# A change to a kernel

A Trainium2 kernel in raw Bass. Each change is traced through the code before it is run; then its result is given, and at the end why.

## The inputs

From the reference program:

~~~python
kernel_name = 'mk_perceiver_d2_seqx_r8_890e76'
~~~

The reference program's inputs, by name, type and shape:

~~~text
x: float32 [32, 64, 256]
ctx_512: float32 [32, 1601, 64]
L0_xattn_Wq: float32 [2048, 256]
L0_xattn_w_kc_q: float32 [16, 128, 192]
L0_xattn_w_kc_kv: float32 [16, 128, 64]
L0_xattn_W_qr: float32 [16, 192, 64]
L0_xattn_W_kr: float32 [16, 64, 64]
L0_xattn_Wo: float32 [256, 2048]
L0_attn_w_qkv: float32 [768, 256]
L0_attn_b_qkv: float32 [768]
L0_attn_w_out: float32 [256, 256]
L0_attn_b_out: float32 [256]
L0_ffn_Wr: float32 [16, 256]
L0_ffn_br: float32 [16]
L0_ffn_W1: float32 [1024, 256]
L0_ffn_W2: float32 [256, 1024]
L1_xattn_Wq: float32 [256, 256]
L1_xattn_Wkv_expand: float32 [512, 64]
L1_xattn_Wout: float32 [256, 256]
L1_attn_Wq: float32 [256, 2048]
L1_attn_bq: float32 [2048]
L1_attn_Wk: float32 [256, 128]
L1_attn_bk: float32 [128]
L1_attn_Wv: float32 [256, 128]
L1_attn_bv: float32 [128]
L1_attn_Wo: float32 [2048, 256]
L1_attn_bo: float32 [256]
L1_ffn_Wr: float32 [256, 8]
L1_ffn_We: float32 [8, 256, 256]
L1_ffn_be: float32 [8, 256]
~~~

## The kernel

This version passes the check below. Parts that the changes do not touch are left out, as marked.

~~~python
from contextlib import ExitStack
import concourse.bass as bass
from concourse import mybir
ALU = mybir.AluOpType
ACT = mybir.ActivationFunctionType
AX = mybir.AxisListType
F32 = mybir.dt.float32
F16 = mybir.dt.float16
I32 = mybir.dt.int32
P = 128
B, S, D = 32, 64, 256
L, DC = 1601, 64
H = 16
TOK = B * S
NT = TOK // P
# ... lines 16 to 21 left out
CH = 416
NCH = KEYS // CH
QT = QC // P
MAXES = QT * NCH
MR = 3
RING = 7
GT = 4
NG = NT // GT
GTOK = GT * P
EPS = 1e-5
FIRST_U = (6, 7)
LAST_U = 20
TURN_U = (2, 3)
# ... lines 35 to 41 stand in the diff
class Steps:
    def __init__(self, engine, sem, base=0):
        self.engine, self.sem, self.base, self.n = engine, sem, base, 0
    def then(self, instruction, passed=None):
        instruction.then_inc(self.sem, 1)
        self.n += 1
        self.engine.wait_ge(self.sem, self.base + self.n)
        if passed:
            self.engine.sem_inc(passed, 1)
LN_STEPS = 14
def layernorm_rows(dve, steps, x_tiles, out_tiles, stats, mv, half_var, root, work, passed=None):
    n = len(x_tiles)
    for t in range(n - 1):
        dve.bn_stats(stats[:, t, :], x_tiles[t])
    steps.then(dve.bn_stats(stats[:, n - 1, :], x_tiles[n - 1]), passed)
    for t in range(n - 1):
        dve.bn_aggr(mv[:, t, :], stats[:, t, :])
    steps.then(dve.bn_aggr(mv[:, n - 1, :], stats[:, n - 1, :]))
    v = mv[:, 0:n, 1]
    dve.tensor_scalar(half_var[:, 0:n], v, EPS, -0.5, ALU.add, ALU.mult)
    steps.then(dve.tensor_scalar(work[:, 0:n], v, EPS, None, ALU.add))
    steps.then(dve.tensor_scalar(root[:, 0:n].bitcast(I32), work[:, 0:n].bitcast(I32), 1, None, ALU.logical_shift_right))
    steps.then(dve.tensor_scalar(root[:, 0:n].bitcast(I32), root[:, 0:n].bitcast(I32), -1.0, float(0x5F3759DF), ALU.mult, ALU.add))
    for _ in range(3):
        steps.then(dve.tensor_tensor(work[:, 0:n], root[:, 0:n], root[:, 0:n], ALU.mult))
        steps.then(dve.tensor_tensor(work[:, 0:n], work[:, 0:n], half_var[:, 0:n], ALU.mult))
        steps.then(dve.scalar_tensor_tensor(out=root[:, 0:n], in0=work[:, 0:n], scalar=1.5, in1=root[:, 0:n], op0=ALU.add, op1=ALU.mult))
    for t in range(n):
        last = dve.tensor_scalar(out_tiles[t], x_tiles[t], mv[:, t, 0:1], root[:, t:t + 1], ALU.subtract, ALU.mult)
    return last
def part_one(nc, a, x_res, ident, own, own_in):
    with ExitStack() as ctx:
        def sb(name, shape, dt=F32):
            return ctx.enter_context(nc.sbuf_tensor(name, shape, dt))
        def sem(name):
            return ctx.enter_context(nc.semaphore(name))
# ... lines 78 to 90 left out
        def load(sp, b, j):
            src = a["ctx"][bass.ds(b, 1), :, :].rearrange("a l d -> (a l) d")
# ... lines 93 to 105 left out
        fold(nc, a, x_res, ident, to_query, to_out, y_cols, load_ahead)
# ... lines 107 to 121 left out
        s_bank = [ctx.enter_context(nc.psum_tensor(f"s_bank{k}", [P, 512], F32)) for k in range(2)]
        m_bank = [ctx.enter_context(nc.psum_tensor(f"m_bank{k}", [P, 512], F32)) for k in range(MR)]
        v_bank = ctx.enter_context(nc.psum_tensor("v_bank", [P, 512], F32))
        w_bank = [ctx.enter_context(nc.psum_tensor(f"w_bank{k}", [P, 512], F32)) for k in range(2)]
# ... lines 126 to 138 left out
        shift_known = sem("shift_known")
        shift_ready = sem("shift_ready")
        shift_placed = [sem(f"shift_placed{c}") for c in range(2)]
        score_ready = sem("score_ready")
        exp_done = sem("exp_done")
        value_done = sem("value_done")
        held_done = sem("held_done")
        sum_added = sem("sum_added")
        sum_ready = sem("sum_ready")
        inverted = sem("inverted")
        spread_ready = sem("spread_ready")
        doubled = sem("doubled")
        kv_filled = sem("kv_filled")
# ... lines 152 to 157 stand in the diff
            step(0, True, False)
            with engine.Fori(1, NT - 1) as i:
                step(i, False, False)
            step(NT - 1, False, True)
        @block.sync
        def _(sp):
            def step(i, is_first, is_last):
                for j in range(2):
                    if not is_last:
                        sp.wait_ge(rope_done, 2 * i + j + 1)
                        load(sp, 2 * i + j + 2, j)
            load_own(sp, a, own, own_in)
            walk(sp, lambda: None, step)
            sp.wait_ge(own_in, 16 * len(OWN))
        @block.gpsimd
        def _(pool):
            def step(i, is_first, is_last):
                for j in range(2):
                    b = 2 * i + j
                    for k in range(1, KT):
                        pool.wait_ge(exp_done, UNITS * b + 2 * k + 2)
                        if k == 1:
                            if not is_first:
                                pool.wait_ge(sum_ready, b - 1)
                            before = probs[0]
                        else:
                            pool.wait_ge(sum_added, (KT - 1) * b + k - 1)
                            before = sums[j]
                        pool.tensor_tensor(sums[j][:, :, :], before[:, :, :], probs[k % RING][:, :, :], ALU.add).then_inc(sum_added, 1)
            walk(pool, lambda: None, step)
# ... lines 188 to 193 left out
        def _(act):
# ... lines 195 to 225 left out
            def step(i, is_first, is_last):
                for j in range(2):
                    b = 2 * i + j
                    ahead = not (is_last and j == 1)
                    if ahead:
                        double(b + 1, 1 - j)
                    for u in range(UNITS):
                        k, half = divmod(u, 2)
                        act.wait_ge(score_ready, UNITS * b + u + 1)
                        if half == 0 and not (is_first and j == 0 and k < RING):
                            last = k - RING
                            batch = b
                            if last < 0:
                                last = max(t for t in range(k, KT, RING))
                                batch = b - 1
# ... lines 241 to 247 stand in the diff
                                query_copy(i + 1)
                            if u == 1:
                                fill_kv(b + 1, 1 - j, first_use=is_first and j == 0)
                            if u == SHIFT_U:
                                for c in range(2 - SHIFT_BY_DVE):
                                    shift_copy(act, b + 1, 1 - j, c)
                            if 0 <= u - TURN_U[j] < 4:
                                key_copy(b + 1, 1 - j, u - TURN_U[j])
            walk(act, first, step)
            hold(B - 1)
        @block.vector
        def _(dve):
            def rope(b, j):
# ... lines 261 to 268 left out
                dve.tensor_tensor(kv_pair[:, :, 0, :], kv_pair[:, :, 0, :], turned[:, :, :], ALU.add).then_inc(rope_done, 1)
# ... lines 270 to 290 left out
            def chunk(b, n):
                dve.wait_ge(chunk_ready, MAXES * b + n + 1)
                dve.tensor_reduce(maxes[:, n // NCH, n % NCH:n % NCH + 1], m_bank[n % MR][:, 0:CH], AX.X, ALU.max).then_inc(chunk_max, 1)
            def shift(b):
                dve.wait_ge(chunk_max, MAXES * (b + 1))
                dve.tensor_reduce(neg_max[:, :], maxes[:, :, :], AX.X, ALU.max, negate=True).then_inc(max_steps, 1)
# ... lines 297 to 310 left out
            def add_out(tile):
                dve.wait_ge(out_ready, tile + 1)
                xt = x_res[:, bass.ds(tile, 1), :].rearrange("p a d -> p (a d)")
                dve.tensor_tensor(xt, w_bank[0][:, 0:D], xt, ALU.add).then_inc(x_added, 1)
# ... lines 315 to 327 left out
            def step(i, is_first, is_last):
                for j in range(2):
                    b = 2 * i + j
                    ahead = not (is_last and j == 1)
                    behind = not (is_first and j == 0)
                    if ahead:
                        if j == 1:
                            query_lows(i + 1)
                        stack(b + 1, 1 - j)
                        key_lows(b + 1, 1 - j)
                    for u in range(UNITS):
                        if ahead:
                            for n in chunks_in(j, u, 0) + chunks_in(j, u, 1):
                                chunk(b + 1, n)
                        if behind and u == SUMS_U:
                            invert(b - 1)
                        if behind and u == SPREAD_U:
                            normalise(b - 1, 1 - j, i)
                        if u == OUT_U and j == 0 and not is_first:
                            add_out(i - 1)
                    if ahead:
                        shift(b + 1)
                        for c in range(2 - SHIFT_BY_DVE, 2):
                            shift_copy(dve, b + 1, 1 - j, c)
# ... lines 352 to 357 stand in the diff
        @block.tensor
        def _(pe):
            def queries(tile, after):
                for piece in range(2):
                    after(piece)
                    for pair in range(4):
                        for c in range(2):
                            h = 8 * piece + 2 * pair
                            last = pe.matmul(w_bank[piece][:, P * pair:P * pair + P],
                                             to_query[:, c, h:h + 2, :].rearrange("p h d -> p (h d)"),
                                             y_cols[:, c, bass.ds(tile * P, P)], start=(c == 0), stop=(c == 1))
                    last.then_inc(query_ready, 1)
# ... lines 370 to 374 left out
            def chunk(b, j, n, first_batch=False):
                if n >= MR:
                    pe.wait_ge(chunk_max, MAXES * b + n - MR + 1)
                elif not first_batch:
# ... lines 379 to 431 left out
            def step(i, is_first, is_last):
                for j in range(2):
                    b = 2 * i + j
                    nb = b + 1
                    ahead = not (is_last and j == 1)
                    behind = not (is_first and j == 0)
                    for u in range(UNITS):
                        if u < 2:
                            pe.wait_ge(shift_placed[u], b + 1)
                        if not (is_first and j == 0 and u < 2):
# ... lines 442 to 486 left out
                        if u == OUT_U and j == 0 and not is_first:
                            project(i - 1)
                        if ahead and u == SHIFT_U:
                            if j == 0 and not is_first:
                                pe.wait_ge(x_added, i)
                            elif behind:
                                pe.wait_ge(norm_done, b)
                            shift_rows(nb, 1 - j)
            walk(pe, first, step)
# ... lines 496 to 501 left out
def fold(nc, a, x_res, ident, to_query, to_out, y_cols, load_ahead):
    HG = 8
    with ExitStack() as ctx:
        def sb(name, shape, dt=F32):
            return ctx.enter_context(nc.sbuf_tensor(name, shape, dt))
        def sem(name):
            return ctx.enter_context(nc.semaphore(name))
# ... lines 509 to 516 left out
        y = sb("y", [P, NG, GT, D])
        stats = sb("stats", [P, GT, 6])
        mv = sb("mv", [P, GT, 2])
        half_var = sb("half_var", [P, GT])
        root = sb("root", [P, GT])
        work = sb("work", [P, GT])
        bank = [ctx.enter_context(nc.psum_tensor(f"fold_bank{k}", [P, 512], F32)) for k in range(8)]
        ident_in = sem("ident_in")
        x_in = [sem(f"x_in{g}") for g in range(NG)]
# ... lines 526 to 531 left out
        ln_steps = sem("ln_steps")
        rows_ready = sem("rows_ready")
        cols_ready = sem("cols_ready")
        cols_copied = sem("cols_copied")
        block = ctx.enter_context(nc.Block())
# ... lines 537 to 542 left out
        def _(sp):
            def load_x(g):
                tiles = slice(GT * g, GT * g + GT)
                sp.dma_start(x_res[:, tiles, :], a["x"].rearrange("(t p) d -> p t d", p=P)[:, tiles, :]).then_inc(x_in[g], 16)
# ... lines 547 to 559 left out
        def _(pe):
            def turn_rows(g):
                pe.wait_ge(rows_ready, g + 1)
# ... lines 563 to 615 left out
        def _(act):
# ... lines 617 to 620 left out
            def cols(g):
                for c in range(2):
                    act.wait_ge(cols_ready, 2 * g + c + 1)
                    act.activation(y_cols[:, c, GTOK * g:GTOK * g + GTOK], bank[FB + (2 * g + c) % 4][:, :], ACT.Copy).then_inc(cols_copied, 1)
# ... lines 625 to 629 left out
            for g in range(1, NG):
# ... lines 631 to 634 left out
        def _(dve):
            for g in range(NG):
                dve.wait_ge(x_in[g], 16)
                steps = Steps(dve, ln_steps, LN_STEPS * g)
                last = layernorm_rows(dve, steps, [x_res[:, GT * g + t, :] for t in range(GT)], [y[:, g, t, :] for t in range(GT)],
                                      stats, mv, half_var, root, work)
                assert steps.n == LN_STEPS
                last.then_inc(rows_ready, 1)
PARTS = 5
# ... lines 644 to 657 left out
def rank_below(dve, steps, logits, n, tri, diff, order, rank, keep, top):
# ... lines 659 to 663 left out
    steps.then(dve.scalar_tensor_tensor(out=flat[1], in0=flat[0], scalar=0.0, in1=flat[1], op0=ALU.is_gt, op1=ALU.add))
    steps.then(dve.tensor_reduce(rank, order, AX.X, ALU.add))
    steps.then(dve.tensor_scalar(keep, rank, top - 0.5, None, ALU.is_lt))
def part_two(nc, a, out_dram, x_res, ident, own):
    with ExitStack() as ctx:
        def sb(name, shape, dt=F32):
            return ctx.enter_context(nc.sbuf_tensor(name, shape, dt))
        def sem(name):
            return ctx.enter_context(nc.semaphore(name))
# ... lines 673 to 692 left out
        att_vo = [sb(f"att{s}_vo", [P, 2, D]) for s in range(2)]
        att_row = [sb(f"att{s}_row", [P, D]) for s in range(2)]
        bank = [ctx.enter_context(nc.psum_tensor(f"bank{k}", [P, 512], F32)) for k in range(8)]
        loads = {
            "att0_in": [(att_w[0][:, :, :, :], "att0_w"), (att_b[0][:, :], "att0_b"), (block_mask[:, :], "block_mask")],
            "ffn_in": [(router0[:, :, :], "router0"), (router0_b[:, :], "router0_b"), (tri0[:, :], "tri0"), (w1[:, :, :], "w1"), (spread[:, :, :], "spread"), (w2[:, :, :], "w2")],
            "cross_in": [(x_wq[:, :, :], "x_wq"), (x_wk[:, :], "x_wk"), (x_wv[:, :], "x_wv"), (head_mask[:, :], "head_mask"), (pair_mask[:, :], "pair_mask"),
                         (causal[:, :], "causal"), (x_wo[:, :, :], "x_wo")],
            "att1_in": [(att_w[1][:, :, :, :], "att1_w"), (att_b[1][:, :], "att1_b")],
            "experts_in": [(router1[:, :, :], "router1"), (tri1[:, :], "tri1"), (experts[:, :, :, :], "experts"), (expert_b[:, :], "expert_b")],
        }
        arrived = {name: sem(name) for name in loads}
        def wait_in(engine, name):
            engine.wait_ge(arrived[name], 16 * len(loads[name]))
        def load_weights(sp):
# ... lines 708 to 721 stand in the diff
        att_shift = sb("att_shift", [P, GT])
        att_sum = sb("att_sum", [P, GT])
        att_inv = sb("att_inv", [P, GT])
        att_p = sb("att_p", [P, GT, P])
        att_pt = sb("att_pt", [P, GTOK])
        logits = sb("logits", [P, GT, NB0])
        diff = sb("diff", [P, GT * NB0 * NB0])
        order = sb("order", [P, GT * NB0 * NB0])
        rank = sb("rank", [P, GT, NB0])
        keep = sb("keep", [P, GT, NB0])
        keep_t = sb("keep_t", [NB0, GTOK], F16)
        hidden = own["wo1"][:, :, :].rearrange("p (c a) d -> p c (a d)", c=HC)
        ctx_first = sb("ctx_first", [DC, 2 * GT, 2, S])
        xq = sb("xq", [P, 2, GTOK])
        xk1 = sb("xk1", [P, GTOK])
        wide_k = [sb(f"wide_k{c}", [P, 2 * GT, HPC, S]) for c in range(2)]
        pair_v = sb("pair_v", [P, 2 * GT, HPC, PV])
        xs = [sb(f"xs{k}", [P, HPC, S]) for k in range(XR)]
        xmax = sb("xmax", [P, XR, HPC])
        xp = [sb(f"xp{k}", [P, HPC * S]) for k in range(2)]
        xpt = [sb(f"xpt{k}", [P, 4, P]) for k in range(2)]
        xinv = sb("xinv", [P, GT, H])
        xo = vals
        xot = xq
        top = sb("top", [P, GT])
        gate = sb("gate", [P, GT, NE])
# ... lines 748 to 757 stand in the diff
        lin_ready = sem("lin_ready")
        lin_copied = sem("lin_copied")
        vals_ready = sem("vals_ready")
        vals_copied = sem("vals_copied")
        vals_by_dve = sem("vals_by_dve")
        att_ready = sem("att_ready")
        att_steps = sem("att_steps")
        att_exp = sem("att_exp")
        att_turned = sem("att_turned")
        att_turned_copied = sem("att_turned_copied")
        att_mixed = sem("att_mixed")
        att_x = sem("att_x")
        x_new = sem("x_new")
# ... lines 771 to 813 left out
        expert_added = sem("expert_added")
        stored = sem("stored")
        block = ctx.enter_context(nc.Block())
        SCALE = [float(D) ** -0.5, 1.0 / P]
        def x_tile(g, t):
            return x_res[:, bass.ds(g * GT + t, 1), :].rearrange("p a d -> p (a d)")
        def x_tiles(g, t, n):
            return x_res[:, bass.ds(g * GT + t, n), :].rearrange("p a d -> p (a d)")
        @block.sync
        def _(sp):
            def load(g):
                sp.dma_start(ctx_first[:, :, :, :], a["ctx_first"][:, bass.ds(g * 2 * GT, 2 * GT), :, :]).then_inc(first_in, 16)
            def step(i, ahead):
                for r in range(2):
                    if ahead or r == 0:
                        sp.wait_ge(xv_ready, 4 * (2 * i + r) + 4)
                        load(2 * i + r + 1)
                for r in range(2):
                    g = 2 * i + r
                    sp.wait_ge(x_new, 2 * PARTS * i + 2 * PARTS - 1 + r)
                    sp.dma_start(out_dram[bass.ds(g * GTOK, GTOK), :].rearrange("(t p) d -> p t d", p=P), x_res[:, bass.ds(g * GT, GT), :]).then_inc(stored, 16)
            sp.dma_start(pair_v[:, :, :, :], a["pair_v"]).then_inc(pair_v_const, 16)
            load(0)
            with sp.Fori(0, NG // 2 - 1) as i:
                step(i, True)
            step(NG // 2 - 1, False)
# ... lines 840 to 846 stand in the diff
                    rows = x_res[:, bass.ds((2 * i + r) * GT, GT), :]
                    pool.tensor_tensor(rows, rows, att_row[s][:, :].unsqueeze(1).broadcast_to([P, GT, D]), ALU.add).then_inc(bias_added, 1)
                def cross_attention(g):
                    wait_in(pool, "cross_in")
                    pool.wait_ge(xk1_copied, g + 1)
                    pool.tensor_tensor(wide_k[1][:, :, :, :], xk1[:, :].rearrange("p (b s) -> p b s", s=S).unsqueeze(2).broadcast_to([P, 2 * GT, HPC, S]),
                                       head_mask[:, :].unsqueeze(1).unsqueeze(3).broadcast_to([P, 2 * GT, HPC, S]), ALU.mult).then_inc(wide1_done, 1)
                    for n in range(SM):
                        pool.wait_ge(xs_max, SM * g + n + 1)
                        pool.tensor_tensor(xs[n % XR][:, :, :], xs[n % XR][:, :, :], xmax[:, n % XR, :].unsqueeze(2).broadcast_to([P, HPC, S]), ALU.subtract).then_inc(xs_shifted, 1)
                for r in range(2):
                    add_row(0, r)
                for r in range(2):
# ... lines 860 to 868 stand in the diff
                        act.activation(yt[:, c, :], bank[c][:, :], ACT.Copy).then_inc(cols_copied, 1)
                def attention(s, r):
                    n = 4 * i + 2 * s + r
                    cols(2 * PARTS * i + 6 * s + r)
                    lins = 4 - 2 * s
                    if r == 0:
                        wait_in(act, f"att{s}_in")
                    before = 12 * i + (8 + 2 * r if s else 4 * r)
                    for c in range(lins):
                        act.wait_ge(lin_ready, before + c + 1)
                        act.activation(lin[:, c, :], bank[2 + c][:, :], ACT.Identity, bias=att_b[s][:, c:c + 1]).then_inc(lin_copied, 1)
                    act.wait_ge(vals_ready, 2 * n + 1)
# ... lines 881 to 887 left out
                def feed_forward(r):
                    g = 2 * i + r
                    cols(2 * PARTS * i + 2 + r)
# ... lines 891 to 896 left out
                def cross_attention(r):
# ... lines 898 to 905 left out
                    cols(2 * PARTS * i + 4 + r)
# ... lines 907 to 918 left out
                def mix_experts(r):
                    g = 2 * i + r
                    cols(2 * PARTS * i + 8 + r)
                    act.wait_ge(gate_shifted, g + 1)
                    act.activation(gate[:, :, :], gate[:, :, :], ACT.Exp).then_inc(gate_exp, 1)
                    act.wait_ge(gate_turned, g + 1)
                    act.activation(gate_t[:, :], bank[7][0:NE, :], ACT.Copy).then_inc(gate_copied, 1)
                for r in range(2):
                    attention(0, r)
                for r in range(2):
                    feed_forward(r)
                for r in range(2):
                    cross_attention(r)
                for r in range(2):
# ... lines 933 to 945 stand in the diff
                    last = layernorm_rows(dve, Steps(dve, ln_steps, LN_STEPS * n), [x_tile(g, t) for t in range(GT)], [y[r][:, t, :] for t in range(GT)],
                                          stats, mv, half_var, root, work, passed=dve_passed)
                    last.then_inc(rows_ready, 1)
# ... lines 949 to 955 stand in the diff
                    g = 2 * i + r
                    normalise_other(3 * s, r)
                    if s == 0 and r == 0:
                        wait_in(dve, "att0_in")
                    dve.wait_ge(att_ready, n + 1)
                    steps = Steps(dve, att_steps, ATT_STEPS * n)
                    steps.then(dve.tensor_tensor(masked[:, :, :], bank[0][:, :].rearrange("p (t k) -> p t k", t=GT),
                                                 block_mask[:, :].unsqueeze(1).broadcast_to([P, GT, P]), ALU.add))
                    steps.then(dve.tensor_reduce(att_shift[:, :], masked[:, :, :], AX.X, ALU.max, negate=True))
                    steps.then(dve.tensor_scalar(att_shift[:, :], att_shift[:, :], SCALE[s], None, ALU.mult))
                    dve.wait_ge(vals_ready, 2 * n + 2)
                    dve.tensor_copy(vals[:, 2:4, :].rearrange("p t d -> p (t d)"), bank[7][:, :]).then_inc(vals_by_dve, 1)
# ... lines 968 to 970 left out
                    for t in range(GT):
                        if t % 2 == 0:
                            dve.wait_ge(att_mixed, 2 * n + t // 2 + 1)
                        last = dve.scalar_tensor_tensor(out=x_tile(g, t), in0=bank[2 + t // 2][:, D * (t % 2):D * (t % 2) + D], scalar=att_inv[:, t:t + 1],
                                                        in1=x_tile(g, t), op0=ALU.mult, op1=ALU.add)
                    last.then_inc(x_new, 1)
                def feed_forward(r):
# ... lines 978 to 982 left out
                    lsteps = Steps(dve, logits_steps, g)
                    lsteps.then(dve.tensor_tensor(logits[:, :, :], bank[2][:, 0:GT * NB0].rearrange("p (t n) -> p t n", n=NB0),
                                                  router0_b[:, :].unsqueeze(1).broadcast_to([P, GT, NB0]), ALU.add))
                    rank_below(dve, Steps(dve, rank_steps, RANK_STEPS * (4 * i + r)), logits[:, :, :], NB0, tri0[:, :],
# ... lines 987 to 993 left out
                    for t, k in enumerate(FFN_BANKS):
                        last = dve.tensor_tensor(x_tile(g, t), bank[k][:, 0:D], x_tile(g, t), ALU.add)
                    last.then_inc(x_new, 1)
                def cross_attention(r):
# ... lines 998 to 1016 left out
                    for n in range(SM):
# ... lines 1018 to 1020 left out
                        dve.tensor_tensor(xs[n % XR][:, :, :], bank[2 + n % 2][:, :].rearrange("p (h s) -> p h s", s=S),
                                          causal[:, :].unsqueeze(1).broadcast_to([P, HPC, S]), ALU.add).then_inc(xs_masked, 1)
                        dve.wait_ge(xs_masked, SM * g + n + 1)
                        dve.tensor_reduce(xmax[:, n % XR, :], xs[n % XR][:, :, :], AX.X, ALU.max).then_inc(xs_max, 1)
# ... lines 1025 to 1030 left out
                    for k in range(2):
                        dve.wait_ge(xout_ready, 2 * g + k + 1)
                        last = dve.tensor_tensor(x_tiles(g, 2 * k, 2), bank[2 + k][:, :], x_tiles(g, 2 * k, 2), ALU.add)
                    last.then_inc(x_new, 1)
                def mix_experts(r):
# ... lines 1036 to 1040 left out
                    steps = Steps(dve, gate_steps, GATE_STEPS * g)
                    lg = logits[:, :, 0:NE]
                    steps.then(dve.tensor_copy(lg, bank[2][:, 0:GT * NE].rearrange("p (t n) -> p t n", n=NE)))
                    steps.then(dve.tensor_reduce(top[:, :], lg, AX.X, ALU.max))
                    dve.tensor_tensor(gate[:, :, :], lg, top[:, :].unsqueeze(2).broadcast_to([P, GT, NE]), ALU.subtract).then_inc(gate_shifted, 1)
                    n2 = GT * NE * NE
                    rank_below(dve, Steps(dve, rank_steps, RANK_STEPS * (4 * i + 2 + r)), lg, NE, tri1[:, :],
# ... lines 1048 to 1051 left out
                    steps.then(dve.tensor_reduce(gsum[:, :], gate[:, :, :], AX.X, ALU.add))
                    steps.then(dve.reciprocal(ginv[:, :], gsum[:, :]))
                    steps.then(dve.tensor_tensor(gate[:, :, :], gate[:, :, :], ginv[:, :].unsqueeze(2).broadcast_to([P, GT, NE]), ALU.mult))
                    for t in range(GT):
                        for e in range(NE):
                            m = NE * t + e
                            if e % 2 == 0:
                                dve.wait_ge(expert_ready, GT * NE // 2 * g + m // 2 + 1)
                            if e > 0:
                                dve.wait_ge(expert_added, GT * NE * g + m)
                            dve.scalar_tensor_tensor(out=x_tile(g, t), in0=bank[3 + e // 2][:, D * (e % 2):D * (e % 2) + D], scalar=gate[:, t, e:e + 1],
                                                     in1=x_tile(g, t), op0=ALU.mult, op1=ALU.add).then_inc(expert_added, 1)
                        if t == 0:
                            dve.wait_ge(expert_added, GT * NE * g + NE)
                            dve.wait_ge(gate_bias_ready, g + 1)
                            for k in range(2):
                                last = dve.tensor_tensor(x_tiles(g, 2 * k, 2), bank[k][:, :], x_tiles(g, 2 * k, 2), ALU.add)
                            last.then_inc(gate_bias_added, 1)
# ... lines 1070 to 1076 stand in the diff
                    feed_forward(r)
                for r in range(2):
                    cross_attention(r)
                for r in range(2):
# ... lines 1081 to 1089 stand in the diff
                    n = 2 * PARTS * i + 2 * part + r
                    pe.wait_ge(rows_ready, n + 1)
                    for c in range(2):
                        for t in range(GT):
# ... lines 1094 to 1100 stand in the diff
                    cols(3 * s, r)
                    lins = 4 - 2 * s
                    if r == 0:
                        wait_in(pe, f"att{s}_in")
                    for c in range(lins):
                        for k in range(2):
                            last = pe.matmul(bank[2 + c][:, :], att_w[s][:, k, c, :], yt[:, k, :], start=(k == 0), stop=(k == 1))
                        last.then_inc(lin_ready, 1)
                    def values(tiles):
                        for t in tiles:
                            for k in range(2):
                                last = pe.matmul(bank[6 + t // 2][:, D * (t % 2):D * (t % 2) + D], yt[:, k, tile(t)], att_vo[s][:, k, :], start=(k == 0), stop=(k == 1))
                        last.then_inc(vals_ready, 1)
# ... lines 1114 to 1132 left out
                def feed_forward(r):
# ... lines 1134 to 1137 left out
                    for t in range(GT):
                        for k in range(2):
                            last = pe.matmul(bank[2][:, NB0 * t:NB0 * t + NB0], yt[:, k, tile(t)], router0[:, k, :], start=(k == 0), stop=(k == 1))
                    last.then_inc(logits0_ready, 1)
                    def hidden_chunk(c):
                        if c >= 2:
                            pe.wait_ge(gelu_done, HC * g + c - 1)
                        for k in range(2):
                            last = pe.matmul(bank[3 + c % 2][:, :], w1[:, k, P * c:P * c + P], yt[:, k, :], start=(k == 0), stop=(k == 1))
# ... lines 1147 to 1170 left out
                def cross_attention(r):
# ... lines 1172 to 1177 left out
                    pe.wait_ge(x_new, 2 * PARTS * i + 4 + r)
# ... lines 1179 to 1184 left out
                    for c in range(2):
                        for k in range(2):
                            last = pe.matmul(bank[c][:, :], x_wq[:, k, P * c:P * c + P], yt[:, k, :], start=(k == 0), stop=(k == 1))
# ... lines 1188 to 1233 left out
                def mix_experts(r):
# ... lines 1235 to 1238 left out
                    for t in range(GT):
                        for k in range(2):
                            last = pe.matmul(bank[2][:, NE * t:NE * t + NE], yt[:, k, tile(t)], router1[:, k, :], start=(k == 0), stop=(k == 1))
                    last.then_inc(logits1_ready, 1)
                    for t in range(GT):
                        for e2 in range(NE // 2):
                            if t > 0:
                                pe.wait_ge(expert_added, GT * NE * g + NE * (t - 1) + 2 * e2 + 2)
                            for k in range(2):
                                last = pe.matmul(bank[3 + e2][:, :], yt[:, k, tile(t)], experts[:, k, 2 * e2:2 * e2 + 2, :].rearrange("p e d -> p (e d)"),
# ... lines 1249 to 1253 left out
                                last = pe.transpose(bank[7][0:NE, tile(t1)], gate[:, t1, :], ident[:, :])
                            last.then_inc(gate_turned, 1)
                            pe.wait_ge(gate_copied, g + 1)
                            for t1 in range(GT):
                                last = pe.matmul(bank[t1 // 2][:, D * (t1 % 2):D * (t1 % 2) + D], gate_t[:, tile(t1)], expert_b[:, :], start=True, stop=True)
                            last.then_inc(gate_bias_ready, 1)
                for r in range(2):
                    attention(0, r)
                for r in range(2):
                    feed_forward(r)
                for r in range(2):
                    cross_attention(r)
                for r in range(2):
# ... lines 1267 to 1272 stand in the diff
       "bo0": [P, D],
       "wv1": [P, D], "wo1": [P, H, D], "bv1": [P, P], "bo1": [P, D]}
# ... lines 1275 to 1289 stand in the diff
        block = ctx.enter_context(nc.Block())
        @block.sync
        def _(sp):
            load_weights(sp)
        @block.tensor
        def _(pe):
            for c in range(2):
                for k in range(2):
                    last = pe.matmul(bank[0][:, D * c:D * c + D], wv0[:, k, P * c:P * c + P], wo0[:, k, :], start=(k == 0), stop=(k == 1))
            last.then_inc(joined, 1)
# ... lines 1300 to 1306 stand in the diff
            pe.matmul(bank[3][:, 0:D], bv1[:, :], wo1_sum[:, :], start=True, stop=True).then_inc(joined, 1)
        @block.scalar
        def _(act):
            for s in range(2):
                act.wait_ge(joined, 2 * s + 1)
# ... lines 1312 to 1318 stand in the diff
def bass_perceiver_two_layers(nc, a, out):
    with ExitStack() as ctx:
# ... lines 1321 to 1326 stand in the diff
def _layouts(i):
    import numpy as np
    c = np.ascontiguousarray
    f = np.float32
    pos = np.concatenate([np.arange(FULL_P * KT).reshape(FULL_P, KT),
                          np.arange(L - (P - FULL_P) * KT, L).reshape(P - FULL_P, KT)])
    inv = (f(1.0) / (f(10000.0) ** (np.arange(0, DC, 2, dtype=f) / f(DC)))).astype(f)
    freqs = (pos[:, :, None].astype(f) * inv).astype(f)
    sin = np.repeat(np.sin(freqs), 2, axis=-1).astype(f)
    cos = np.repeat(np.cos(freqs), 2, axis=-1).astype(f)
    sin[:, :, :DC // 2] *= -1
    repeated = np.zeros((P, KT), bool)
# ... lines 1339 to 1344 left out
    out = {
        "x": i["x"].reshape(TOK, D), "ctx": i["ctx_512"],
# ... lines 1347 to 1367 left out
    out |= {
# ... lines 1369 to 1371 left out
        "wv0": w_qkv[2 * D:].reshape(2, P, D).transpose(1, 0, 2), "wo0": chunks(i["L0_attn_w_out"].T),
        "bv0": np.broadcast_to(b_qkv[2 * D:].reshape(2, P).T[:, :, None], (P, 2, P)), "bo0": rows(i["L0_attn_b_out"]),
        "wv1": i["L1_attn_Wv"].T, "wo1": i["L1_attn_Wo"].reshape(H, P, D).transpose(1, 0, 2),
        "bv1": np.broadcast_to(i["L1_attn_bv"][:, None], (P, P)), "bo1": rows(i["L1_attn_bo"]),
# ... lines 1376 to 1402 left out
~~~

## The check

Each version is built for the chip and then run in the instruction-level simulator with its race detector on. The run must end, and the outputs must be finite and agree with the reference within bounds. A version can fail by a data race, a semaphore race, a deadlock, NaN or inf, wrong values, a read of memory that it has not written, or a refusal by the build. The simulator fills memory that was never written with NaN and refuses most reads of bytes that still belong to an earlier tile. The race detector takes semaphore waits and drains, with what follows from them, as order. Queue order serves between TensorE's matmuls and transposes, except in the row-tile case below; on another engine it does not order a compute instruction's write after an earlier compute instruction's read, whatever the distance. It also counts as data races, when nothing orders them, two engines on one PSUM bank and 32-partition quadrant, reads included; two matmuls from different row tiles of one tiling mode into one bank and quadrant; and two Pool instructions in which different Q7 cores both read or both write the same 16 partitions, the cores being counted from each operand's start partition. A wait on an engine's compute instruction covers its earlier compute instructions. Most reads of SBUF or PSUM bytes last written under another tensor's name are refused, padding included.

## Change 1, to the kernel above

~~~diff
--- before.py
+++ after.py
@@ -35,7 +35,6 @@
 SUMS_U, SPREAD_U, OUT_U = 8, 12, 16
 SHIFT_U = 22
 SHIFT_BY_DVE = 1
-HOLD_U = 0
 SLOTS = [[(u, place) for u in range(FIRST_U[j], LAST_U + 1) for place in range(2) if place == 0 or u % 2 == 1] for j in range(2)]
 def chunks_in(j, u, place):
     return [n for n in range(MAXES) if SLOTS[j][n * len(SLOTS[j]) // MAXES] == (u, place)]
@@ -152,6 +151,7 @@
         norm_done = sem("norm_done")
         out_ready = sem("out_ready")
         x_added = sem("x_added")
+        heads_summed = sem("heads_summed")
         block = ctx.enter_context(nc.Block())
         def walk(engine, first, step):
             first()
@@ -241,7 +241,7 @@
                             act.wait_ge(value_done, KT * batch + last + 1)
                             act.wait_ge(sum_added, (KT - 1) * batch + max(last, 1))
                         act.activation(probs[k % RING][:, half, :], s_bank[u % 2][:, :], ACT.Exp).then_inc(exp_done, 1)
-                        if u == HOLD_U and not (is_first and j == 0):
+                        if u == 0 and not (is_first and j == 0):
                             hold(b - 1, first_use=is_first and j == 1)
                         if ahead:
                             if j == 1 and u == 1:
@@ -352,6 +352,8 @@
                     if not is_last:
                         rope(b + 2, j)
             walk(dve, first, step)
+            dve.wait_ge(own_in, 16 * len(OWN))
+            dve.tensor_reduce(own["wo1_sum"][:, :], own["wo1"][:, :, :].rearrange("p h d -> p d h"), AX.X, ALU.add).then_inc(heads_summed, 1)
             invert(B - 1)
             normalise(B - 1, 1, NT - 1)
             add_out(NT - 1)
@@ -708,14 +710,19 @@
             for name, pairs in loads.items():
                 for dst, source in pairs:
                     sp.dma_start(dst, a[source]).then_inc(arrived[name], 16)
-        fold_values(nc, bank, own, att_vo, att_row, load_weights)
         y = [sb(f"y2_{r}", [P, GT, D]) for r in range(2)]
-        yt = sb("yt", [P, 2, GTOK])
         stats = sb("stats2", [P, GT, 6])
         mv = sb("mv2", [P, GT, 2])
         half_var = sb("half_var2", [P, GT])
         root = sb("root2", [P, GT])
         work = sb("work2", [P, GT])
+        ln_steps = sem("ln2_steps")
+        rows_ready = sem("rows2_ready")
+        def normalise_first(dve):
+            layernorm_rows(dve, Steps(dve, ln_steps), [x_res[:, t, :] for t in range(GT)], [y[0][:, t, :] for t in range(GT)],
+                           stats, mv, half_var, root, work).then_inc(rows_ready, 1)
+        fold_values(nc, bank, own, att_vo, att_row, load_weights, normalise_first)
+        yt = sb("yt", [P, 2, GTOK])
         lin = sb("lin", [P, 4, GTOK])
         vals = sb("vals", [P, GT, D])
         masked = sb("masked", [P, GT, P])
@@ -748,10 +755,8 @@
         gsum = sb("gsum", [P, GT])
         ginv = sb("ginv", [P, GT])
         gate_t = sb("gate_t", [NE, GTOK])
-        ln_steps = sem("ln2_steps")
         dve_passed = sem("dve_passed")
         pool_passed = sem("pool_passed")
-        rows_ready = sem("rows2_ready")
         cols_ready = sem("cols2_ready")
         cols_copied = sem("cols2_copied")
         bias_added = sem("bias_added")
@@ -840,7 +845,7 @@
             sp.wait_ge(stored, 16 * NG)
         @block.gpsimd
         def _(pool):
-            with pool.Fori(0, NG // 2) as i:
+            def step(i, is_last):
                 def add_row(s, r):
                     pool.wait_ge(rows_ready, 2 * PARTS * i + 6 * s + r + 1)
                     pool.sem_inc(pool_passed, 1)
@@ -860,9 +865,12 @@
                     cross_attention(2 * i + r)
                 for r in range(2):
                     add_row(1, r)
+            with pool.Fori(0, NG // 2 - 1) as i:
+                step(i, False)
+            step(NG // 2 - 1, True)
         @block.scalar
         def _(act):
-            with act.Fori(0, NG // 2) as i:
+            def step(i, is_last):
                 def cols(n):
                     for c in range(2):
                         act.wait_ge(cols_ready, 2 * n + c + 1)
@@ -933,13 +941,16 @@
                     attention(1, r)
                 for r in range(2):
                     mix_experts(r)
+            with act.Fori(0, NG // 2 - 1) as i:
+                step(i, False)
+            step(NG // 2 - 1, True)
         @block.vector
         def _(dve):
             square = "p (t i j) -> p t i j"
-            with dve.Fori(0, NG // 2) as i:
+            def step(i, is_last):
                 def normalised(part, r):
                     n = 2 * PARTS * i + 2 * part + r
-                    g = 2 * i + r
+                    g = 2 * i + r + (2 if part == PARTS else 0)
                     if part > 0:
                         dve.wait_ge(x_new, n - 1)
                     dve.sem_inc(dve_passed, 1)
@@ -949,7 +960,7 @@
                 def normalise_other(part, r):
                     if r == 0:
                         normalised(part, 1)
-                    elif part + 1 < PARTS:
+                    elif part + 1 < PARTS or not is_last:
                         normalised(part + 1, 0)
                 def attention(s, r):
                     n = 4 * i + 2 * s + r
@@ -1070,7 +1081,6 @@
                             dve.wait_ge(gate_bias_added, g + 1)
                     dve.wait_ge(expert_added, GT * NE * (g + 1))
                     dve.sem_inc(x_new, 1)
-                normalised(0, 0)
                 for r in range(2):
                     attention(0, r)
                 for r in range(2):
@@ -1081,9 +1091,12 @@
                     attention(1, r)
                 for r in range(2):
                     mix_experts(r)
+            with dve.Fori(0, NG // 2 - 1) as i:
+                step(i, False)
+            step(NG // 2 - 1, True)
         @block.tensor
         def _(pe):
-            with pe.Fori(0, NG // 2) as i:
+            def step(i, is_last):
                 def tile(t):
                     return slice(P * t, P * t + P)
                 def cols(part, r):
@@ -1094,7 +1107,7 @@
                             last = pe.transpose(bank[c][:, tile(t)], y[r][:, t, P * c:P * c + P], ident[:, :])
                         last.then_inc(cols_ready, 1)
                     pe.wait_ge(cols_copied, 2 * n + 2)
-                    if part + r > 0:
+                    if part + r > 0 or is_last:
                         pe.wait_ge(x_new, n)
                 def attention(s, r):
                     n = 4 * i + 2 * s + r
@@ -1267,6 +1280,9 @@
                     attention(1, r)
                 for r in range(2):
                     mix_experts(r)
+            with pe.Fori(0, NG // 2 - 1) as i:
+                step(i, False)
+            step(NG // 2 - 1, True)
 OWN = {"wv0": [P, 2, D],
        "wo0": [P, 2, D],
        "bv0": [P, 2, P],
@@ -1275,15 +1291,14 @@
 def load_own(sp, a, own, own_in):
     for name in OWN:
         sp.dma_start(own[name][tuple(slice(None) for _ in OWN[name])], a[name]).then_inc(own_in, 16)
-def fold_values(nc, bank, own, att_vo, att_row, load_weights):
+def fold_values(nc, bank, own, att_vo, att_row, load_weights, normalise_first):
     with ExitStack() as ctx:
         def sb(name, shape, dt=F32):
             return ctx.enter_context(nc.sbuf_tensor(name, shape, dt))
         def sem(name):
             return ctx.enter_context(nc.semaphore(name))
-        wv0, wo0, bv0, bo0, wv1, wo1, bv1, bo1 = (own[name] for name in OWN)
-        wo1_sum = sb("wo1_sum", [P, D])
-        heads_summed = sem("heads_summed")
+        wv0, wo0, bv0, bo0, wv1, _, bv1, bo1 = (own[name] for name in OWN)
+        wo1_sum = own["wo1_sum"]
         joined = sem("joined")
         joined_copied = sem("joined_copied")
         rows_made = sem("rows_made")
@@ -1300,7 +1315,6 @@
             for k in range(2):
                 last = pe.matmul(bank[1][:, 0:D], bv0[:, k, :], wo0[:, k, :], start=(k == 0), stop=(k == 1))
             last.then_inc(joined, 1)
-            pe.wait_ge(heads_summed, 1)
             for c in range(2):
                 last = pe.matmul(bank[2][:, D * c:D * c + D], wv1[:, P * c:P * c + P], wo1_sum[:, :], start=True, stop=True)
             last.then_inc(joined, 1)
@@ -1312,7 +1326,7 @@
                 act.activation(att_vo[s][:, :, :].rearrange("p k d -> p (k d)"), bank[2 * s][:, :], ACT.Copy).then_inc(joined_copied, 1)
         @block.vector
         def _(dve):
-            dve.tensor_reduce(wo1_sum[:, :], wo1[:, :, :].rearrange("p h d -> p d h"), AX.X, ALU.add).then_inc(heads_summed, 1)
+            normalise_first(dve)
             for s, bo in enumerate((bo0, bo1)):
                 dve.wait_ge(joined, 2 * s + 2)
                 dve.tensor_tensor(att_row[s][:, :], bank[2 * s + 1][:, 0:D], bo[:, :], ALU.add).then_inc(rows_made, 1)
@@ -1321,6 +1335,7 @@
         x_res = ctx.enter_context(nc.sbuf_tensor("x_res", [P, NT, D], F32))
         ident = ctx.enter_context(nc.sbuf_tensor("ident", [P, P], F32))
         own = {name: ctx.enter_context(nc.sbuf_tensor(name, shape, F32)) for name, shape in OWN.items()}
+        own["wo1_sum"] = ctx.enter_context(nc.sbuf_tensor("wo1_sum", [P, D], F32))
         own_in = ctx.enter_context(nc.semaphore("own_in"))
         part_one(nc, a, x_res, ident, own, own_in)
         part_two(nc, a, out, x_res, ident, own)
~~~

### Trace

1. Hunks in order.
   - `HOLD_U` becomes literal 0.
   - `heads_summed` moves to part one.
   - Part one's DVE tail gains a wait on `own_in` and the `wo1` → `wo1_sum` reduce.
   - Part two allocates `y`, `stats`..`work`, `ln_steps` and `rows_ready` before `fold_values`. `normalise_first` is passed in. `yt` follows.
   - Pool, ACT, DVE and PE loops become `Fori(0, NG // 2 - 1)` plus `step(NG // 2 - 1, True)`.
   - `normalised` gains part 5 with g + 2. `normalise_other` reaches it when not last. `normalised(0, 0)` leaves the loop.
   - PE `cols` gets `or is_last` on its `x_new` wait.
   - `fold_values` loses its own `wo1_sum`, the reduce and PE's `heads_summed` wait, and gains `normalise_first`.
   - `own["wo1_sum"]` is allocated at the top, 1 KiB per partition.

2. `HOLD_U` was 0, so `u == 0` keeps the same trip. Other uses would sit in left-out lines; none is printed.

3. Is the moved reduce fed? `load_own` runs over `OWN`, whose eight names exclude `wo1_sum`, and each transfer adds 16. `dve.wait_ge(own_in, 16 * len(OWN))` asks for 128, the full total, so every load has landed before `wo1` is read. SP issues these DMAs before its walk, so nothing they need depends on the DVE tail. The wait cannot hang.

4. Who orders `wo1_sum` before PE's matmul into `bank[2]`, now that `pe.wait_ge(heads_summed, 1)` is gone? The reduce sits before `invert(B - 1)`, `normalise(B - 1, 1, NT - 1)` and `add_out(NT - 1)`. `add_out` waits for `out_ready`, PE's product of the normalised heads. PE needs those heads before projecting, and a wait on a later DVE instruction covers the reduce. The exact PE wait is left out. The printed code also shows that the block boundary orders engines: fold's PE reads `wv0` with no wait of its own, resting on SP's final `own_in` wait in part one. The matmul is therefore ordered after the write.

5. `hidden` is a view of `own["wo1"]` and is written in part two. The last read of `wo1` is now in part one, two blocks earlier, and the name is the same. The unpacking `wv0, wo0, bv0, bo0, wv1, _, bv1, bo1` matches the order of `OWN`, and rebinding `_` later is harmless.

6. `normalise_first`: x_res tiles 0..3 were finished by `add_out(0..3)` long before the end, and PE waits `x_added` for those. Only tile 15 is fresh at the end, and it is not read. Step count: 1 bn_stats, 1 bn_aggr, 1 work, 2 for root, 9 in the three rounds, total 14 = `LN_STEPS`. So `ln_steps` ends at 14 and `rows_ready` at 1. The next call, n = 1, has base 14 and first wait 15, which fits.

7. Scratch reuse between n = 0 and n = 1: the final scalings of n = 0 read `mv` and `root`. `normalised(0, 1)` writes `stats`, whose reader bn_aggr was waited by step 2. It then waits 15, whose instruction follows the scalings on DVE and covers them, and only then writes `mv`. `y[1]` is another buffer. No race.

8. `dve_passed` now lacks the two increments of n = 0. Could a waiter fall short? The printed lines only increment it: the entry of `normalised` and `passed=dve_passed`. Pool's `add_row` is wholly printed and waits `rows_ready` alone. A waiter could only be in left-out lines.

9. Loop counts: NT = 16, NG = 4, so `Fori(0, 1)` makes one trip and the tail is i = 1. DVE calls: n = 1..9 in step 0, then `normalise_other(4, 1)` gives `normalised(5, 0)`, n = 10, g = 0 + 0 + 2 = 2. In step 1, n = 11..19, and `is_last` stops n = 20. `ln_steps` bases run 14·n without a gap, and `rows_ready` reaches 20. The call in `mix_experts` is left out, but n = 9 can come only from `normalise_other(4, 0)`, so part 4 does call it.

10. Does n = 10 hang? It waits `x_new` ≥ 9. In step 0, attention, feed forward, cross attention and attention give 8, and `mix_experts(0)` makes it 9 by `dve.sem_inc(x_new, 1)` before `mix_experts(1)` begins. It is met.

11. Does n = 10 overwrite `y[0]` while PE still reads it? The last reader is `cols(4, 0)`, n = 8, before the matmuls of `mix_experts(0)`. DVE has waited `expert_ready` from those matmuls, and matmuls complete in order by the Trainium skill's TensorE page. `mv` and `root` from n = 9 were last read before the `expert_added` waits on later DVE instructions. Both close.

12. PE at i = 1, part 0, r 0 (n = 10): `rows_ready` 11 may now arrive while DVE is still in `mix_experts(1)`. The transposes write banks 0 and 1 before the new `x_new` wait. Can DVE be reading those banks for the gate bias? DVE reads them at t = 0, then waits `gate_bias_added`, then runs t = 1. PE at t = 2 waits `expert_added` ≥ GT·NE·g + NE + 2, an increment of t = 1, after the bank reads. PE must pass t = 2 and 3 before `cols`, so the banks are free.

13. ACT then copies into `yt`. Its `cols_ready` wait covers PE's earlier matmuls reading `yt`. After `cols_copied` ≥ 22, PE waits `x_new` ≥ 10 because `is_last`, so DVE has finished banks 3 and up before attention writes banks 2 to 7. For i = 0, n = 0 the omitted wait would ask for 0.

14. Pool at i = 1: `add_row(0, 0)` waits `rows_ready` ≥ 11 and adds to tiles 8..11. Those were read by n = 10, whose last scaling carries the increment. DVE at that time writes group 1, tiles 4..7. SP stores groups 0 and 1. Both are disjoint from Pool's tiles 8..11. In step 0, threshold 1 is met already.

15. Tail step with plain integers: `bass.ds` on ints is already used by SP's `step(NG // 2 - 1, False)`. Helpers are nested in `step`, so `i` and `is_last` are bound.

16. Space: part one and part two each gain 1 KiB, and part two's order of allocation changes. The total cannot be formed from the printed shapes. The moved tensors are fully written under their own names before any read.

17. The riskiest new access is PE's early transposes into banks 0 and 1 for n = 10, closed by the `expert_added` wait at t = 2, with `x_new` ≥ 10 guarding the other banks. What stays open is an unseen `dve_passed` waiter and the 1 KiB. The forecast is a pass.

Verdict before the run: it passes the check (chance of passing: 86 in 100).

### Result

The version passed the check.

## Why change 1 passed

A near version failed with a data race:

~~~text
PsumBankConflict: PSUM bank conflict (core 0): PE WRITE(bank3) and the earlier DVE READ(bank3) both use PSUM bank 3, partitions 0-31, and nothing orders them: the earlier instruction is DVE instruction #2327 and engine PE is only synchronized with DVE instructions through #2325.
[cut]
~~~

From that version to this one:

~~~diff
--- before.py
+++ after.py
@@ -1108,5 +1108,5 @@
                         last.then_inc(cols_ready, 1)
                     pe.wait_ge(cols_copied, 2 * n + 2)
-                    if part + r > 0:
+                    if part + r > 0 or is_last:
                         pe.wait_ge(x_new, n)
                 def attention(s, r):
~~~

The easiest place to break is PE's entry to the last step. `elif part + 1 < PARTS or not is_last:` lets DVE run layer norm n = 10 before the expert adds of `mix_experts(1)`, so `rows_ready` 11 no longer says those adds are done. Before the change, `normalised(0, 0)` stood at the head of each trip, behind them on DVE, so PE's `rows_ready` wait implied they had finished.

PE's own last waits in `mix_experts`, `NE * (t - 1) + 2 * e2 + 2`, reach only the adds of tile 2 when t = 3. Tile 3's reads of `bank[3 + e // 2]` remain open. The line that closes them is `if part + r > 0 or is_last:` with `pe.wait_ge(x_new, n)`: at n = 10 it asks for 10, and the tenth increment follows `dve.wait_ge(expert_added, GT * NE * (g + 1))`.

The near version lacks only `or is_last`. Its message has PE writing bank 3 after DVE read #2327, with PE synchronized through #2325. The pair is likely the matmul into `bank[2 + c]` at c = 1 and an add of tile 3. The rule, from the message and the PSUM skill page: two engines on one bank and quadrant need an order, reads included.

On a chip. No chip run of this version is shown, and a pass in the simulator leaves that open.

The trace in hindsight. Step 13 decided it: `x_new` ≥ 10 at n = 10 guards the banks that attention writes, and the near version's bank 3 conflict shows that this wait is needed. Step 17 ranks the transposes into banks 0 and 1 as riskiest and gives that wait second place; the near run failed on bank 3. Step 12's own closing by the t = 2 wait holds on recount.

Steps 4, 8, 9 and 16 rested partly on left-out lines: PE's wait for the normalised heads, a possible `dve_passed` waiter, the call inside `mix_experts`, and the space total. The pass settles these for the checker: `wo1_sum` is ordered, nothing hangs, and the build finds room.

To carry over. When a producer's work for the next trip is hoisted above the end of the current one, check what its semaphore used to imply about the consumer's PSUM banks, and look for an explicit wait that now covers the last reads.
